# A change to a kernel

A Trainium2 kernel in raw Bass. Each change is traced through the code before it is run; then its result is given, and at the end why.

## The inputs

From the reference program:

~~~python
kernel_name = 'mk_xattn_ffn_d2_seqx_r8_4cc5ed'
~~~

The reference program's inputs, by name, type and shape:

~~~text
x: float32 [32, 128, 128]
ctx_1024: float32 [32, 128, 128]
mask_BxSxS2_ik1: int32 [32, 128, 128]
L0_xattn_Wq: float32 [128, 128]
L0_xattn_Wk: float32 [128, 128]
L0_xattn_Wv: float32 [128, 128]
L0_xattn_Wo: float32 [128, 128]
L0_ffn_W1: float32 [512, 128]
L0_ffn_b1: float32 [512]
L0_ffn_W2: float32 [128, 512]
L0_ffn_b2: float32 [128]
L1_xattn_Wq: float32 [128, 128]
L1_xattn_bq: float32 [128]
L1_xattn_Wk: float32 [32, 128]
L1_xattn_bk: float32 [32]
L1_xattn_Wv: float32 [32, 128]
L1_xattn_bv: float32 [32]
L1_xattn_Wo: float32 [128, 128]
L1_xattn_bo: float32 [128]
L1_xattn_ln_g: float32 [128]
L1_xattn_ln_b: float32 [128]
L1_ffn_wg_red: float32 [16, 128]
L1_ffn_wg: float32 [8, 16]
L1_ffn_w1: float32 [8, 128, 512]
L1_ffn_b1: float32 [8, 512]
L1_ffn_w2: float32 [8, 512, 128]
L1_ffn_b2: float32 [8, 128]
~~~

## The kernel

This version passes the check below. Parts that the changes do not touch are left out, as marked.

~~~python
from contextlib import ExitStack
from functools import partial
import numpy as np
import concourse.bass as bass
from concourse import mybir
ALU = mybir.AluOpType
ACT = mybir.ActivationFunctionType
AX = mybir.AxisListType
F32 = mybir.dt.float32
BF16 = mybir.dt.bfloat16
F16 = mybir.dt.float16
I32 = mybir.dt.int32
B, S, D = 32, 128, 128
# ... lines 14 to 17 left out
EXPERTS, GATE = 8, 16
# ... lines 19 to 21 left out
PAIRS = B // 2
BODY = 6
# ... lines 24 to 26 left out
NB = (B - AHEAD) // BODY
# ... lines 28 to 36 left out
VCOL = 32
HALF = VCOL // 2
# ... lines 39 to 43 left out
SCORE_AT, TOKEN_AT = 2 * D, 2 * D + 1
TOKENS = B * S
BLOCKS = B + EXPERTS - 1
DUMMIES = BLOCKS - B
REGION = TOKENS + 128
TURNS = 3
# ... lines 50 to 55 stand in the diff
def build(nc, a, out):
    ctx = ExitStack()
    with ctx:
        def sb(name, shape, dt=F32):
            return ctx.enter_context(nc.sbuf_tensor(name, shape, dt))
        sems = {}
        def sem(name):
            if name not in sems:
                sems[name] = ctx.enter_context(nc.semaphore(name))
            return sems[name]
        def count(value):
            return max(value, 0) if isinstance(value, int) else value
        SCORE = ctx.enter_context(nc.psum_tensor("score", [128, 2, 512], F32))
        SCORET = ctx.enter_context(nc.psum_tensor("scoreT", [128, 2, 512], F32))
        bank = [SCORE[:, 0, :], SCORE[:, 1, :], SCORET[:, 0, :], SCORET[:, 1, :]]
# ... lines 71 to 75 left out
        QK = bank[6]
# ... lines 77 to 81 left out
        XR = sb("XR", [128, B, RW])
        X = XR[:, :, D:2 * D]
        LX = XR[:, :, D - EXPERTS:2 * D]
        LOGITS = XR[:, :, D - EXPERTS:D]
# ... lines 86 to 114 left out
        rank = sb("rank", [128, EXPERTS])
        ctxT = [sb(f"ctxT{i}", [128, PAIR]) for i in range(3)]
        adj = [sb(f"adj{i}", [128, 2, 128], I32) for i in range(3)]
        mask = sb("mask", [128, BODY, 128], BF16)
        swapped = sb("swapped", [128, BODY, 128], BF16)
# ... lines 120 to 135 left out
        Vc = sb("Vc", [128, BODY, HEADS * VCOL])
# ... lines 137 to 145 left out
        omv = sb("omv", [128, BODY, 2])
        orstd = sb("orstd", [128, BODY])
# ... lines 148 to 172 left out
        lg = sb("lg", [128, MOST, EXPERTS])
        ex = sb("ex", [128, MOST, EXPERTS])
        cand = sb("cand", [128, MOST, EXPERTS])
        product = sb("product", [128, MOST, EXPERTS])
        chosen = sb("chosen", [128, MOST, EXPERTS], F16)
        both = sb("both", [128, EXPERTS], F16)
        sums = sb("sums", [128, EXPERTS], F16)
        regions = sb("regions", [128, EXPERTS])
        top = sb("top", [128, 3, B])
# ... lines 182 to 185 left out
        nothing = blank[:, 0, 0:PAIR // 2].bitcast(BF16)
# ... lines 187 to 192 left out
        before = sb("before", [128, 128], F16)
# ... lines 194 to 202 left out
        other_loads = [
# ... lines 204 to 209 left out
            (F1b[:], a["F1b"]), (WGR[:], a["WGR"]), (rank[:], a["rank"].partition_broadcast(128)),
# ... lines 211 to 223 left out
        def p_slot(L, k, half):
            return (2 * (L * B + k % BODY) + half) % SLOTS_OF_P
# ... lines 226 to 228 left out
        body = {}
        def run(step, t):
            body["i"] = t // BODY
            step(t, t % BODY)
        def run_early(step, p):
            if isinstance(p, int) and p >= PAIRS - EARLY:
                run(step, p - (PAIRS - EARLY) - AHEAD)
        def body_loop(eng, step, first=-AHEAD, before=None, end=B + 3, nb=NB):
            for t in range(first, BODY):
# ... lines 238 to 240 left out
            with eng.Fori(1, nb) as i:
                body["i"] = i
                for j in range(BODY):
                    step(i * BODY + j, j)
            for t in range(nb * BODY, end):
# ... lines 246 to 248 left out
        def body_steps(step, first, end, before=None):
# ... lines 250 to 264 left out
        def is_batch(t):
            return not isinstance(t, int) or 0 <= t < B
        def is_pair(p):
            return not isinstance(p, int) or 0 <= p < PAIRS
        def pair(k):
            return body["i"] * (BODY // 2) + k // 2
        def turn(k):
            return k // 2 % 3
        def unit_of(tile):
            return next(n for n, (_, end) in enumerate(UNITS) if tile < end)
        def turns(k):
            return body["i"] + k // BODY + 1
# ... lines 277 to 281 left out
        def _(sp):
# ... lines 283 to 288 left out
            def attention(L):
                T0, P0 = L * B, L * PAIRS
                n_kv = (HEADS, KV1)[L]
                def known(value):
                    return value if isinstance(value, int) else sp.snap(value)
# ... lines 294 to 305 left out
                def stack_free(p):
                    read = 4 * P0 if L and isinstance(p, int) and p < 3 else known(4 * (p + P0 - 2))
# ... lines 308 to 332 left out
                def swap_mask(k):
                    p, b = pair(k), turn(k)
                    if is_pair(p):
                        slots = slice(k % BODY, k % BODY + 2)
# ... lines 337 to 374 left out
            sp.dma_start(rows_d[0:DUMMIES * 128, 0:2 * D].rearrange("(n p) w -> p n w", p=128),
                         zero.unsqueeze(1).broadcast_to([128, DUMMIES, 2 * D])).then_inc(sem("rows_blank"), 16)
# ... lines 377 to 406 left out
        def _(pe):
# ... lines 408 to 412 left out
            def attention(L, folds={}):
# ... lines 414 to 423 left out
                        pe.wait_ge(sem("v_ready"), count((p + P0) - 1))
# ... lines 425 to 427 left out
                def project_q(k, half):
                    p = pair(k)
                    if is_pair(p) and half <= 1 - L:
                        if half == 0:
                            pe.wait_ge(sem("xnT_ready"), p + P0 + 1)
                            if L == 0 and isinstance(p, int) and p == 1:
                                pe.wait_ge(sem("q_rotated"), 2)
                            elif L == 0:
# ... lines 436 to 442 left out
                def base_logits(k):
                    p = pair(k)
                    if is_pair(p):
                        pe.wait_ge(sem("xnT_ready"), p + P0 + 1)
                        pe.wait_ge(sem("k_full"), p + P0)
                        if not isinstance(p, int) or p == 0:
# ... lines 449 to 452 left out
                def project_k(k, half):
                    p, b = pair(k), turn(k)
                    if is_pair(p) and half <= 1 - L:
                        if half == 0:
                            pe.wait_ge(sem(f"ctx_loaded{L}{b}"), 16 * turns(k))
                            if L == 0 and isinstance(p, int) and p == 0:
                                pass
                            elif L == 0:
# ... lines 461 to 464 left out
                        at = SCORE[:, 0, :] if L == 0 and isinstance(p, int) and p == 0 else QK
                        mm = nc.tensor.matmul(at[:, half * PAIR:(half + 1) * PAIR], W0[:, 3, :] if half else WK, ctxT[b][:],
                                              start=True, stop=True)
                        if half == 1 - L:
                            mm.then_inc(sem("k_projected"), 1)
                def project_v(k, t):
                    p, b = pair(k), turn(k)
                    if is_pair(p):
# ... lines 473 to 480 stand in the diff
                        mm.then_inc(sem("v_projected"), 1)
                def halves(a):
                    return slice(a * TILE, (a + 1) * TILE)
                def masks_of_scores(k):
                    for r in range(2):
                        for c in range(2):
                            rows_ = (swapped, mask)[c == r][halves(r), k % BODY, :]
                            nc.tensor.matmul(SCORE[halves(c), r, :].rearrange("p (h n) -> p h n", h=HQ), negI[halves(r), halves(r)],
                                             rows_.unsqueeze(1).broadcast_to([TILE, HQ, 128]),
                                             start=True, stop=False, skip_group_check=True)
                def masks_of_scoresT(k):
                    for c in range(2):
                        for r in range(2):
                            at = r ^ c
                            rows_ = (mask, swapped)[c][halves(r), k % BODY, :]
                            nc.tensor.matmul(SCORET[:, r, :].rearrange("p (h q) -> p h q", h=HQ)[:, :, halves(at)], rows_,
                                             negI[halves(r), halves(r)].unsqueeze(1).broadcast_to([TILE, HQ, TILE]),
                                             start=(c == 0), stop=False, skip_group_check=True)
                def scores(t, half, k):
# ... lines 500 to 508 left out
                    if L:
                        pe.sem_inc(sem("scores_free"), 1)
# ... lines 511 to 543 left out
                def headed_seen(t):
                    if not isinstance(t, int) or t >= 0:
                        pe.wait_ge(sem(f"out_norm{L}"), NORM * t + 2)
                def pv(t, half, k):
# ... lines 548 to 552 left out
                        pe.wait_ge(sem("v_ready"), (pair(k) + P0) + 1)
                    pe.wait_ge(sem("exp_done"), 2 * (t + T0) + half + 1)
                    for r in range(2):
                        c = half * 2 + r
                        for i in range(HQ):
                            at = (packed_head(c, i) if L == 0 else c) * VCOL - r * HALF
                            mm = nc.tensor.matmul(PVOUT[VCOL * i:VCOL * (i + 1), half * 128:(half + 1) * 128],
                                                  Vc[:, k % BODY, at:at + VCOL],
                                                  P32[:, 2 * p_slot(L, k, half) + r, i * 128:(i + 1) * 128],
                                                  start=(r == 0), stop=(r == 1))
                    mm.then_inc(sem("pv_done"), 1)
# ... lines 564 to 569 left out
                def max_transpose(t, k):
                    if L == 0 and (not isinstance(t, int) or t - 3 <= B):
                        pe.wait_ge(sem("attn_added"), count(t - 3))
                    if is_batch(t):
                        if L and isinstance(t, int) and t == 0:
# ... lines 575 to 579 left out
                        if L and isinstance(t, int) and t == 1:
# ... lines 581 to 588 left out
                def qk_read(k):
                    if k % 2 == 0 and is_pair(pair(k + 6)):
                        pe.wait_ge(sem("base_read"), pair(k + 6) + 1)
                    elif k % 2 == 1 and is_pair(pair(k + 5)):
                        pe.wait_ge(sem("k_full"), pair(k + 5) + P0 + 1)
                def out_project(t, k):
                    if is_batch(t):
# ... lines 596 to 599 left out
                            pe.wait_ge(sem("attn_added"), t + T0)
                        pe.wait_ge(sem("outT_ready"), t + T0 + 1)
                        if isinstance(t, int) and t + 2 in folds:
                            folds[t + 2]()
                        mm = nc.tensor.matmul(OUTX if L else OUTP, oT[:], WO, start=True, stop=True)
# ... lines 605 to 612 stand in the diff
                        return
# ... lines 614 to 621 stand in the diff
                        nc.tensor.matmul(RANKS[:, (k + 1) * EXPERTS:m * EXPERTS].rearrange("p (t e) -> p t e", e=EXPERTS), onesh[:],
                                         chosen[:, k:k + 1, :].broadcast_to([128, m - 1 - k, EXPERTS]),
                                         start=False, stop=False, skip_group_check=True)
                    nc.tensor.matmul(flat.rearrange("p (t e) -> p t e", e=EXPERTS), onesh[:],
                                     sums[:].unsqueeze(1).broadcast_to([128, m, EXPERTS]),
                                     start=False, stop=True, skip_group_check=True).then_inc(sem("ranked"), 1)
                def step(t, j):
# ... lines 629 to 642 left out
                    if j % 2 == 0:
                        project_k(j + 6, 0)
                        project_k(j + 6, 1)
                    else:
                        if L:
# ... lines 648 to 655 stand in the diff
                    if is_pair(p):
                        pe.wait_ge(sem("f_xn_ready"), 2 * p + 2)
                        pe.wait_ge(sem("f_xnT_ready"), count(p - 1))
                        for h in range(2):
                            mm = nc.tensor.transpose(bank[b][:, h * S:(h + 1) * S], fxn[:, b, h, :], eye[:])
# ... lines 661 to 679 left out
                def step(p, b):
                    last = isinstance(p, int) and p == PAIRS - 1
                    transposes(p + 2, b)
                    up(p + 1, 1 - b)
                    if not last:
                        run_early(early, p)
                    if isinstance(p, int) and p == 0:
                        pe.wait_ge(sem("attn_added"), B)
                    down(p, b)
                    if last:
# ... lines 690 to 766 left out
        def _(act):
            act.wait_ge(sem("ones_set"), 1)
            nc.scalar.activation(warm[:], ones[:, 0:1], ACT.Exp).then_inc(sem("warm"), 1)
            def attention(L):
# ... lines 771 to 792 left out
                def values(k):
                    p = pair(k)
                    if is_pair(p):
                        n_kv = (HEADS, KV1)[L]
                        src = VAL.rearrange("p (b n) -> p b n", b=2)[:, :, 0:n_kv * DK]
                        j = k % BODY
                        act.wait_ge(sem("v_projected"), p + P0 + 1)
                        act.wait_ge(sem("pv_done"), count(4 * (p + P0) - 8))
                        nc.scalar.copy(Vc[:, j:j + 2, 0:n_kv * VCOL].rearrange("p b (h e) -> p b h e", e=VCOL)[:, :, :, 0:DK],
                                       src.rearrange("p b (h d) -> p b h d", d=DK)).then_inc(sem("v_ready"), 1)
                def exps(t, half, k):
                    if is_batch(t):
                        act.wait_ge(sem("scoresT_ready"), 2 * (t + T0) + half + 1)
                        act.wait_ge(sem("pv_done"), count(2 * (t + T0) + half - 2))
                        at = 2 * p_slot(L, k, half)
                        nc.scalar.activation(P32[:, at:at + 2, :], SCORET[:], ACT.Exp, scale=SCALE).then_inc(sem("exp_done"), 1)
                def evac_outs(t):
                    if is_batch(t):
                        act.wait_ge(sem("pv_done"), 2 * (t + T0) + 2)
# ... lines 812 to 825 left out
                def normalise(k, tiles):
                    p = pair(k)
                    if is_pair(p):
                        if L == 0:
                            group = next(g for g, (_, end) in enumerate(GROUPS) if 2 * p < end) if isinstance(p, int) else len(GROUPS) - 1
# ... lines 831 to 834 left out
                        for i in tiles:
                            x = X[:, 2 * p + i, :] if isinstance(p, int) else X[:, bass.ds(p * 2 + i, 1), :].rearrange("p o d -> p (o d)")
                            at = slice(2 * p + i, 2 * p + i + 1) if isinstance(p, int) else bass.ds(p * 2 + i, 1)
                            nc.scalar.activation(xn[:, i, :], x, ACT.Identity, bias=xsh[:, at], scale=xrs[:, at]
                                                 ).then_inc(sem("xn_ready"), 1)
                def gate_exp(tile):
                    n = unit_of(tile)
                    at = slice(tile, tile + 1)
                    act.wait_ge(sem("m_shifted"), n + 1)
                    act.wait_ge(sem("logits_centred"), n + 1)
                    nc.scalar.activation(ex[:, tile - UNITS[n][0], :], lg[:, tile - UNITS[n][0], :], ACT.Exp, scale=mrstd[:, at]
                                         ).then_inc(sem("gate_exp"), 1)
                def normalise_out(tile):
                    n = unit_of(tile)
                    at = slice(tile, tile + 1)
                    act.wait_ge(sem("m_shifted"), n + 1)
                    act.wait_ge(sem("logits_centred"), n + 1)
                    nc.scalar.activation(XR[:, tile, 0:D], X[:, tile, :], ACT.Identity, bias=mshift[:, at], scale=mrstd[:, at]
# ... lines 853 to 860 left out
                def normals_at(t):
                    late = {30: (22,), 31: (23, 24, 25), 32: (26, 27), 34: (28, 29), 36: (30, 31)}
                    if t in late:
                        return late[t]
# ... lines 865 to 869 left out
                def step(t, j):
# ... lines 871 to 888 left out
                    if isinstance(t, int) and t == -AHEAD:
                        normalise(j + 8, (0, 1))
                    elif L == 0:
# ... lines 892 to 895 left out
                    elif j % 2 == 1:
# ... lines 897 to 960 left out
        def _(pool):
# ... lines 962 to 970 left out
            def rstd_of(name, index, n, mv_, rs_, depth=1):
                pool.wait_ge(sem(name + "_stats"), count(2 * n * (index + 1)))
                pool.wait_ge(sem(name), count(n * (index + 1 - depth)))
                nc.gpsimd.tensor_tensor(rs_, mv_[:, :, 1:2].rearrange("p n o -> p (n o)"), powers[:, 5:5 + n], ALU.add).then_inc(sem(name + "_rstd"), 1)
                pool.wait_ge(sem(name + "_rstd"), 2 * index + 1)
                nc.gpsimd.tensor_tensor(rs_, rs_, powers[:, 0:n], ALU.pow).then_inc(sem(name + "_rstd"), 1)
            def x_shift(name, tiles, n, index):
                nc.gpsimd.tensor_tensor(xsd[:, tiles], xmv[:, tiles, 1], powers[:, 5:6].broadcast_to([128, n]), ALU.add
                                        ).then_inc(sem(name + "_rstd"), 1)
                pool.wait_ge(sem(name + "_rstd"), 3 * index + 1)
                nc.gpsimd.tensor_tensor(xrs[:, tiles], xsd[:, tiles], powers[:, 0:1].broadcast_to([128, n]), ALU.pow
                                        ).then_inc(sem(name + "_rstd"), 1)
                pool.wait_ge(sem(name + "_rstd"), 3 * index + 2)
                nc.gpsimd.tensor_tensor(xsh[:, tiles], xmv[:, tiles, 0], xrs[:, tiles], ALU.mult).then_inc(sem(name + "_rstd"), 1)
                pool.wait_ge(sem(name + "_rstd"), 3 * index + 3)
                nc.gpsimd.tensor_tensor(xsh[:, tiles], zero[:, 0:n], xsh[:, tiles], ALU.subtract).then_inc(sem(name), 2)
            def x_deviation(tiles, index):
                pool.wait_ge(sem("shifted1_rstd"), 3 * index + 2)
                nc.gpsimd.tensor_tensor(xsd[:, tiles], xsd[:, tiles], xrs[:, tiles], ALU.mult).then_inc(sem("x_deviated"), 2)
# ... lines 990 to 993 left out
            def attention(L):
                T0, P0 = L * B, L * PAIRS
                def by_vector(p, which):
                    return L == 0 and which == 1 and isinstance(p, int) and p == 0
                def whole(k, which):
                    p = pair(k)
                    if is_pair(p) and not by_vector(p, which):
# ... lines 1001 to 1003 left out
                        nc.gpsimd.tensor_tensor(full[which][:], rotA[which][:], rotB[which][:], ALU.add).then_inc(sem(f"{nm}_full"), 1)
# ... lines 1005 to 1015 left out
                def split_max(t, k):
                    if is_batch(t):
# ... lines 1018 to 1020 left out
                        nc.gpsimd.tensor_tensor(negp[:, :, 0, :], nm, zero[:, 0:HEADS].rearrange("p (r h) -> p r h", r=2), ALU.add).then_inc(sem("negmax_split"), 1)
# ... lines 1022 to 1026 left out
                def out_rstd(u):
                    if is_pair(u):
                        tiles = slice(2 * u % BODY, 2 * u % BODY + 2)
                        pool.wait_ge(sem("out_norm1"), 8 * u + 8)
                        pool.wait_ge(sem("attn_added"), count(2 * u + 2 + B - BODY))
                        nc.gpsimd.tensor_tensor(orstd[:, tiles], omv[:, tiles, 1], powers[:, 5:7], ALU.add).then_inc(sem("out_rstd"), 1)
                        pool.wait_ge(sem("out_rstd"), 2 * u + 1)
                        nc.gpsimd.tensor_tensor(orstd[:, tiles], orstd[:, tiles], powers[:, 0:2], ALU.pow).then_inc(sem("out_rstd"), 1)
                def add_bias(k):
                    p = pair(k)
                    if is_pair(p):
# ... lines 1038 to 1040 left out
                        nc.gpsimd.tensor_tensor(x, x, bias1[:].unsqueeze(1).broadcast_to([128, 2, EXPERTS + 128]), ALU.add
                                                ).then_inc(sem("x_biased"), 1)
                def mean_rstd(n):
                    tiles = slice(*UNITS[n])
                    m = UNITS[n][1] - UNITS[n][0]
                    rs = mrstd[:, tiles]
                    pool.wait_ge(sem("m_aggregated"), UNITS[n][1])
                    nc.gpsimd.tensor_tensor(rs, mmv[:, tiles, 1], powers[:, 5:6].broadcast_to([128, m]), ALU.add).then_inc(sem("m_rstd"), 1)
# ... lines 1049 to 1057 stand in the diff
                        pool.wait_ge(sem("slots_ready"), n + 1)
                        pool.wait_ge(sem("scored"), n + 1)
                        pool.wait_ge(sem("m_normal"), t + 1)
                        nc.gpsimd.indirect_dma_start(out=rows_d, out_offset=bass.IndirectOffsetOnAxis(ap=sloti[:, t:t + 1], axis=0),
                                                     in_=XR[:, t, :], in_offset=None).then_inc(sem("scattered"), 16)
                def step(t, j):
# ... lines 1064 to 1068 left out
                    if L == 0:
# ... lines 1070 to 1073 left out
                        if isinstance(t, int) and 1 <= t <= 4:
                            x_group(2 + t)
                    if L:
                        if j % 2 == 0:
                            add_bias(j + 4)
                        if t in UNIT_AT:
                            mean_rstd(UNIT_AT[t])
# ... lines 1081 to 1094 left out
            def ffn_bias(p):
                if is_pair(p):
                    pool.wait_ge(sem("f_xn_ready"), 2 * p + 2)
                    x = X[:, 2 * p:2 * p + 2, :] if isinstance(p, int) else X[:, bass.ds(p * 2, 2), :]
                    nc.gpsimd.tensor_tensor(x, x, rowsb[:, 2:3, :].broadcast_to([128, 2, 128]), ALU.add).then_inc(sem("f_biased"), 1)
# ... lines 1100 to 1121 left out
            def step(j, r, turn):
                pool.wait_ge(sem("b_y_ready"), count(j + 1))
                pool.sem_inc(sem("going_out"), 1)
# ... lines 1125 to 1131 left out
        def _(dve):
# ... lines 1133 to 1143 left out
            def norm_stats(name, index, n, src, st_, mv_):
# ... lines 1145 to 1147 left out
                dve.sem_inc(sem("stats_seen"), 1)
                for i in range(n):
                    nc.vector.bn_aggr(mv_[:, i, :], st_[:, i, :]).then_inc(sem(name + "_stats"), 1)
            def norm_apply(name, index, n, src, mv_, rs_, dst):
                dve.wait_ge(sem(name + "_rstd"), count(2 * (index + 1)))
                for i in range(n):
                    nc.vector.tensor_scalar(dst(i), src(i), mv_[:, i, 0:1], rs_[:, i:i + 1], ALU.subtract, ALU.mult
                                            ).then_inc(sem(name), 1)
            def attention(L, folds={}):
# ... lines 1157 to 1159 left out
                def x_of(p):
                    if isinstance(p, int):
                        return lambda i: X[:, 2 * p + i, :]
                    return lambda i: X[:, bass.ds(p * 2 + i, 1), :].rearrange("p o d -> p (o d)")
                def rotate(k, which):
# ... lines 1165 to 1170 left out
                    first_k = L == 0 and which == 1 and isinstance(p, int) and p == 0
                    at = SCORE[:, 0, :] if first_k else QK
                    for tab, dst, off in ((cosT, rotA, 0), (sinT, rotB, PAIR)):
                        ins = nc.vector.tensor_tensor(
                            dst[which][:].rearrange("p (b s) -> p b s", b=2),
                            at[:, off:off + PAIR].rearrange("p (b s) -> p b s", b=2),
                            tab[:].unsqueeze(1).broadcast_to([128, 2, 128]), ALU.mult)
# ... lines 1178 to 1180 left out
                def cut_first_k():
                    h, f, r = pieces[0][:, 3, :], full[1][:], rest[1][:]
                    dve.wait_ge(sem("k_rotated"), 2)
                    nc.vector.tensor_tensor(f, rotA[1][:], rotB[1][:], ALU.add).then_inc(sem("k_full"), 1)
# ... lines 1185 to 1189 left out
                def values(k):
                    p, j = pair(k), k % BODY
                    if is_pair(p):
                        m = n_kv * DK
                        dve.wait_ge(sem("v_projected"), p + P0 + 1)
                        dve.wait_ge(sem("pv_done"), count(4 * (p + P0) - 8))
                        v = Vc[:, j:j + 2, 0:n_kv * VCOL].rearrange("p b (h e) -> p b h e", e=VCOL)[:, :, :, 0:DK]
                        bias = rowsb[:, 0, 0:m].rearrange("p (h d) -> p h d", d=DK).unsqueeze(1).broadcast_to([128, 2, n_kv, DK])
                        src = VAL.rearrange("p (b n) -> p b n", b=2)[:, :, 0:m].rearrange("p b (h d) -> p b h d", d=DK)
                        nc.vector.tensor_tensor(v, src, bias, ALU.add).then_inc(sem("v_ready"), 1)
                def make_mask(t, k):
# ... lines 1201 to 1211 left out
                    nc.vector.scalar_tensor_tensor(mask[:, k % BODY:k % BODY + 2, :], adj[turn(k)][:], 0.0,
                                                   above.unsqueeze(1).broadcast_to([128, 2, 128]), ALU.is_equal, ALU.max
# ... lines 1214 to 1226 left out
                def norm_out(t):
                    if is_batch(t):
                        dve.wait_ge(sem("out_transposed"), count(t + T0))
                        dve.wait_ge(sem(f"out_norm{L}"), NORM * t + 1)
                        nc.vector.tensor_tensor(onorm[:].rearrange("p (h d) -> p h d", d=DK), headed[:, :, 0:DK],
                                                rden[:].unsqueeze(2).broadcast_to([128, HEADS, DK]), ALU.mult).then_inc(sem(f"out_norm{L}"), 1)
                def out_stats(t, k):
                    if is_batch(t):
                        dve.wait_ge(sem(f"out_norm{L}"), NORM * t + 2)
                        dve.wait_ge(sem("out_rstd"), count(2 * (t // 2) - BODY + 2))
                        nc.vector.bn_stats(ostat[:], onorm[:]).then_inc(sem(f"out_norm{L}"), 1)
                        dve.wait_ge(sem(f"out_norm{L}"), NORM * t + 3)
                        dve.sem_inc(sem("stats_seen"), 1)
                        nc.vector.bn_aggr(omv[:, k % BODY, :], ostat[:]).then_inc(sem(f"out_norm{L}"), 1)
                def pair_of(t, k):
                    return t // 2 if isinstance(t, int) else pair(k)
                def add_out(t, k):
                    if is_batch(t):
                        dve.wait_ge(sem("out_projected"), t + T0 + 1)
                        if L == 0:
                            x = X[:, t, :] if isinstance(t, int) else X[:, bass.ds(t, 1), :].rearrange("p o d -> p (o d)")
                            nc.vector.tensor_tensor(x, x, OUTP, ALU.add).then_inc(sem("attn_added"), 1)
                        else:
                            if k % 2 == 1 and is_pair(pair(k + 9)):
                                dve.wait_ge(sem("q_full"), pair(k + 9) + P0 + 1)
                            elif k % 2 == 0 and is_pair(pair(k + 8)):
# ... lines 1253 to 1255 left out
                            nc.vector.scalar_tensor_tensor(LX[:, t, :], OUTX, orstd[:, k % BODY:k % BODY + 1], LX[:, t, :], ALU.mult, ALU.add
                                                           ).then_inc(sem("attn_added"), 1)
                def base_values(k):
                    p = pair(k)
                    if is_pair(p):
                        tiles = slice(2 * p, 2 * p + 2)
# ... lines 1262 to 1264 left out
                        nc.vector.tensor_tensor(LOGITS[:, tiles, :], BASE.rearrange("p (t e) -> p t e", e=EXPERTS),
                                                xsd[:, tiles].unsqueeze(2).broadcast_to([128, 2, EXPERTS]), ALU.mult).then_inc(sem("base_read"), 1)
# ... lines 1267 to 1269 left out
                        nc.vector.bn_stats(mstats[:, t, :], X[:, t, :]).then_inc(sem("m_stats"), 1)
                def aggregate(t):
                    if is_batch(t):
                        dve.wait_ge(sem("m_stats"), t + 1)
                        nc.vector.bn_aggr(mmv[:, t, :], mstats[:, t, :]).then_inc(sem("m_aggregated"), 1)
# ... lines 1275 to 1304 stand in the diff
                    nc.vector.tensor_tensor(sums[:], sums[:], both[:], ALU.add).then_inc(sem("summed"), 1)
                def mean_shift(n):
                    tiles, _ = unit(n)
                    dve.wait_ge(sem("m_rstd"), 2 * n + 2)
                    nc.vector.scalar_tensor_tensor(mshift[:, tiles], mmv[:, tiles, 0], -1.0, mrstd[:, tiles], ALU.mult, ALU.mult
                                                   ).then_inc(sem("m_shifted"), 1)
                def score(n):
                    tiles, m = unit(n)
                    dve.wait_ge(sem("gate_exp"), UNITS[n][1])
                    nc.vector.tensor_reduce(top[:, 2, tiles], ex[:, 0:m], AX.X, ALU.add).then_inc(sem("gate_summed"), 1)
                    dve.wait_ge(sem("gate_summed"), n + 1)
                    nc.vector.reciprocal(XR[:, tiles, SCORE_AT], top[:, 2, tiles]).then_inc(sem("scored"), 1)
                def scored_first(t):
                    return UNIT_AT.get(t - 2) if t > 30 else None
                def scored_last(t):
                    return UNIT_AT.get(t - 3) if t <= 28 else None
                def step0(t, j):
                    if isinstance(t, int) and 0 <= t <= 3:
# ... lines 1323 to 1326 left out
                    else:
                        rotate(j + 5, 1)
                    maxima(t + 2, 1, j + 2)
                    denominators(t - 1)
                    norm_out(t - 1)
                    if isinstance(t, int) and t in folds:
# ... lines 1333 to 1356 stand in the diff
                    out_stats(t - 1, j - 1)
                    if j % 2 == 1:
                        make_mask(t, j + 5)
                    if scored_last(t) is not None:
                        score(scored_last(t))
                step = (step0, step1)[L]
                return step
            def ffn(early):
                def x_of(p):
                    if isinstance(p, int):
# ... lines 1367 to 1375 left out
                def add(p):
                    dve.wait_ge(sem("f_biased"), p + 1)
                    for h in range(2):
                        dve.wait_ge(sem("f_down"), 2 * p + h + 1)
                        x = x_of(p)(h)
                        nc.vector.tensor_tensor(x, x, bank[(4, 7)[h]][:, 0:128], ALU.add).then_inc(sem("f_added"), 1)
# ... lines 1382 to 1388 left out
                def step(p, b):
# ... lines 1390 to 1393 left out
                    add(p)
# ... lines 1395 to 1407 left out
            def end_rows():
                dve.wait_ge(sem("counted"), 1)
                nc.vector.tensor_scalar(ends[:], bank[6][0:1, 0:EXPERTS], 0.0, None, ALU.add).then_inc(sem("ends_ready"), 1)
            def table():
                c = bank[6][:, 0:EXPERTS]
                n = first[:, 1, 0:EXPERTS]
                nc.vector.tensor_scalar(n, c, 63.5, 1.0 / 128, ALU.add, ALU.mult).then_inc(sem("placing"), 1)
                dve.wait_ge(sem("placing"), 1)
                nc.vector.tensor_scalar(n, n, BIG_ROUND, None, ALU.add).then_inc(sem("placing"), 1)
# ... lines 1417 to 1419 left out
                nc.vector.tensor_tensor_scan(first[:, 0, 1:EXPERTS + 1], n, zero[:, 0:EXPERTS], 0.0, ALU.add, ALU.add).then_inc(sem("placing"), 1)
                dve.wait_ge(sem("placing"), 4)
                over = [1, BLOCKS, EXPERTS]
                nc.vector.tensor_tensor(past[:, 0], blk[:].unsqueeze(2).broadcast_to(over),
                                        first[0:1, 0, 1:EXPERTS + 1].unsqueeze(1).broadcast_to(over), ALU.is_ge).then_inc(sem("placing"), 1)
                nc.vector.scalar_tensor_tensor(first[0:1, 2, 0:EXPERTS], rank[0:1, :], float(REGION), zero[0:1, 0:EXPERTS],
                                               ALU.mult, ALU.add).then_inc(sem("placing"), 1)
                dve.wait_ge(sem("placing"), 6)
                nc.vector.scalar_tensor_tensor(first[0:1, 2, 0:EXPERTS], first[0:1, 0, 0:EXPERTS], -128.0, first[0:1, 2, 0:EXPERTS],
                                               ALU.mult, ALU.add).then_inc(sem("placing"), 1)
                nc.vector.tensor_reduce(place[:, 0, :], past[:, 0], AX.X, ALU.add).then_inc(sem("placing"), 1)
# ... lines 1431 to 1434 left out
                nc.vector.tensor_tensor(past[:, 1], past[:, 0], steps[:].unsqueeze(1).broadcast_to(over), ALU.mult).then_inc(sem("placing"), 1)
                dve.wait_ge(sem("placing"), 11)
                nc.vector.tensor_reduce(place[:, 1, :], past[:, 1], AX.X, ALU.add).then_inc(sem("placing"), 1)
                dve.wait_ge(sem("placing"), 12)
                nc.vector.scalar_tensor_tensor(place[:, 2, :], blk[:], 128.0, place[:, 1, :], ALU.mult, ALU.add).then_inc(sem("placing"), 1)
                dve.wait_ge(sem("placing"), 13)
                nc.vector.tensor_scalar(base[:], place[:, 2, :], float(EXPERTS * REGION), None, ALU.add).then_inc(sem("expert_ready"), 1)
            def experts():
# ... lines 1443 to 1446 left out
                def step(j, r, turn):
# ... lines 1448 to 1450 left out
                    if 0 <= j < BLOCKS:
# ... lines 1452 to 1456 left out
                        nc.vector.scalar_tensor_tensor(XB[r][:, 0:D], b2e[r], XB[r][:, SCORE_AT - D:SCORE_AT - D + 1],
                                                       XB[r][:, 0:D], ALU.mult, ALU.add).then_inc(sem("b_biased"), 1)
                    read_expert(j + 3)
                    if 0 <= j < BLOCKS:
                        dve.wait_ge(sem("b_biased"), count(j + 1))
                        dve.wait_ge(sem("b_down"), count(j + 1))
                        nc.vector.scalar_tensor_tensor(by[r][:, 0:D], bank[4 + r][:, 0:D], XB[r][:, SCORE_AT - D:SCORE_AT - D + 1],
                                                       XB[r][:, 0:D], ALU.mult, ALU.add).then_inc(sem("b_y_ready"), 1)
# ... lines 1465 to 1490 left out
            def sum_weights():
                dve.wait_ge(sem("weights_loaded"), LOADED)
                for i, w in enumerate(FW):
                    nc.vector.tensor_reduce(qred[:, i:i + 1], w, AX.X, ALU.add, apply_absolute_value=True).then_inc(sem("abs_summed"), 1)
            def mean_abs():
                dve.wait_ge(sem("abs_total"), 1)
                nc.vector.tensor_scalar(qgam[:], SUMS, 1.0 / (FF * D), 1e-5, ALU.mult, ALU.add).then_inc(sem("mean_abs"), 1)
                dve.wait_ge(sem("mean_abs"), 1)
                nc.vector.reciprocal(qred[:], qgam[:]).then_inc(sem("mean_abs"), 1)
            def quantize(i):
                w = FW[i]
                dve.wait_ge(sem("mean_abs"), 2)
                nc.vector.tensor_scalar(w, w, qred[:, i:i + 1], 1.0, ALU.mult, ALU.min).then_inc(sem(f"quant{i}"), 1)
                dve.wait_ge(sem(f"quant{i}"), 1)
                nc.vector.tensor_scalar(w, w, -1.0, BIG_ROUND, ALU.max, ALU.add).then_inc(sem(f"quant{i}"), 1)
                dve.wait_ge(sem(f"quant{i}"), 2)
                nc.vector.tensor_scalar(w, w, BIG_ROUND, None, ALU.subtract).then_inc(sem("quantized"), 1)
            def gate_square():
                sum_weights()
                nc.vector.tensor_tensor(wgs[:, 0, :], wgr[:], wgr[:], ALU.mult).then_inc(sem("gate_unit"), 1)
                dve.wait_ge(sem("gate_unit"), 1)
                nc.vector.tensor_reduce(wgn[:, 0:1], wgs[:, 0, :], AX.X, ALU.add).then_inc(sem("gate_unit"), 1)
            def gate_unit():
# ... lines 1514 to 1519 left out
                nc.vector.tensor_scalar(wgs[:, 1, :], wgr[:], wgn[:, 0:1], None, ALU.mult).then_inc(sem("gate_unit"), 1)
# ... lines 1521 to 1525 left out
            def gate_plain():
                dve.wait_ge(sem("gate_joined"), 1)
                nc.vector.tensor_copy(Wcp[:], FOLD[:, 0:EXPERTS]).then_inc(sem("gate_plain"), 1)
                nc.vector.tensor_scalar(lnb[:], ones[:], cols[:, 3:4], None, ALU.mult).then_inc(sem("ln_scaled"), 1)
                nc.vector.tensor_scalar(bob[:], ones[:], cols[:, 4:5], None, ALU.mult).then_inc(sem("ln_scaled"), 1)
            def gate_centred():
                dve.wait_ge(sem("gate_plain"), 1)
                dve.wait_ge(sem("gate_total"), 1)
                nc.vector.scalar_tensor_tensor(Wc[:], FOLD[:, 0:EXPERTS], -1.0 / D, Wcp[:], ALU.mult, ALU.add).then_inc(sem("gate_centred"), 1)
            def scale_norm():
# ... lines 1536 to 1538 left out
                nc.vector.tensor_scalar(W1G[:], W1X[:], cols[:, 2:3], None, ALU.mult).then_inc(sem("ln_scaled"), 1)
            def fold_bias():
                dve.wait_ge(sem("ln_summed"), 1)
                nc.vector.tensor_tensor(bias1[:, EXPERTS:], FOLD[:, EXPERTS:], rowsb[:, 1, :], ALU.add).then_inc(sem("ln_folded"), 1)
                nc.vector.tensor_copy(bias1[:, 0:EXPERTS], FOLD[:, 0:EXPERTS]).then_inc(sem("ln_folded"), 1)
            def fold_norm():
                dve.wait_ge(sem("ln_summed"), 2)
                nc.vector.scalar_tensor_tensor(W1X[:], FOLD, -1.0 / D, W1G[:], ALU.mult, ALU.add).then_inc(sem("ln_folded"), 1)
# ... lines 1547 to 1552 stand in the diff
            body_loop(dve, step, START, {-3: partial(x_group, 2), B - 8: gate_square, B - 2: partial(begin, 0),
                                         B - 1: partial(begin, 1), B: partial(begin, 2), B + 1: regions_set})
            every()
            dve.wait_ge(sem("regions_set"), 2)
            body_steps(early, EARLY - AHEAD, LAST, {B + 5: end_rows})
# ... lines 1558 to 1579 left out
def kernel(**inputs):
# ... lines 1581 to 1583 left out
    g = {k: np.asarray(v) for k, v in inputs.items()}
# ... lines 1585 to 1600 left out
    arrays = {
# ... lines 1602 to 1612 left out
        "rank": (EXPERTS - np.arange(EXPERTS)).astype(np.float32),
# ... lines 1614 to 1623 left out
    for name, v in arrays.items():
# ... lines 1625 to 1631 left out
~~~

## The check

Each version is built for the chip and then run in the instruction-level simulator with its race detector on. The run must end, and the outputs must be finite and agree with the reference within bounds. A version can fail by a data race, a semaphore race, a deadlock, NaN or inf, wrong values, a read of memory that it has not written, or a refusal by the build. The simulator fills memory that was never written with NaN and refuses most reads of bytes that still belong to an earlier tile. The race detector takes semaphore waits and drains, with what follows from them, as order. Queue order serves between TensorE's matmuls and transposes, except in the row-tile case below; on another engine it does not order a compute instruction's write after an earlier compute instruction's read, whatever the distance. It also counts as data races, when nothing orders them, two engines on one PSUM bank and 32-partition quadrant, reads included; two matmuls from different row tiles of one tiling mode into one bank and quadrant; and two Pool instructions in which different Q7 cores both read or both write the same 16 partitions, the cores being counted from each operand's start partition. A wait on an engine's compute instruction covers its earlier compute instructions. Most reads of SBUF or PSUM bytes last written under another tensor's name are refused, padding included.

## Change 1, to the kernel above

~~~diff
--- before.py
+++ after.py
@@ -50,6 +50,8 @@
 SLOTS_OF_P = 3
 UNITS = ((0, 6), (6, 12), (12, 18), (18, 22), (22, 26), (26, 28), (28, 30), (30, 32))
 UNIT_AT = {end + 3: n for n, (_, end) in enumerate(UNITS)}
+SPREAD, HALF_SPREAD = 3, 4
+PICKED_AT = {at + (2 if n < SPREAD else 1 if n < HALF_SPREAD else 0): n for at, n in UNIT_AT.items()}
 MOST = max(end - lo for lo, end in UNITS)
 LAST = B + 6
 BIG_ROUND = 12582912.0
@@ -473,8 +475,8 @@
                         pe.wait_ge(sem("v_ready"), count(p + P0))
                         if is_pair(p + 1):
                             pe.wait_ge(sem("xnT_ready"), p + P0 + 2)
-                        if L and ranked_at(t - 1, (k - 5) % BODY) is not None:
-                            pe.wait_ge(sem("ranks_read"), ranked_at(t - 1, (k - 5) % BODY) + 1)
+                        if L and ranked_in(t, (k - 4) % BODY) is not None:
+                            pe.wait_ge(sem("ranks_read"), ranked_in(t, (k - 4) % BODY) + 2)
                         for h in range(2):
                             o = VAL[:, h * 128:h * 128 + m]
                             mm = nc.tensor.matmul(o, ctxT[b][:, h * S:(h + 1) * S], WV, start=True, stop=True)
@@ -605,8 +607,12 @@
                         mm.then_inc(sem("out_projected"), 1)
                 def ranked_at(t, j):
                     if isinstance(t, int):
-                        return UNIT_AT.get(t)
-                    return body["i"] - 1 if j == 3 else None
+                        return PICKED_AT.get(t)
+                    return body["i"] - 1 if j == 5 else None
+                def ranked_in(t, j):
+                    if isinstance(t, int):
+                        return PICKED_AT.get(t - 1)
+                    return body["i"] - 2 if j == 0 else None
                 def ranks(t, j):
                     n = ranked_at(t, j)
                     if n is None:
@@ -614,8 +620,7 @@
                     m = UNITS[n][1] - UNITS[n][0] if isinstance(n, int) else MOST
                     flat = RANKS[:, 0:m * EXPERTS]
                     pe.wait_ge(sem("chosen_ready"), n + 1)
-                    if not isinstance(n, int) or n:
-                        pe.wait_ge(sem("ranks_read"), n)
+                    pe.wait_ge(sem("ranks_read"), n + 1)
                     nc.tensor.matmul(flat, before[:], chosen[:, 0:m, :].rearrange("p t e -> p (t e)"),
                                      start=True, stop=False, skip_group_check=True)
                     for k in range(m - 1):
@@ -648,8 +653,8 @@
                             base_logits(j + 7)
                         project_q(j + 7, 0)
                         project_q(j + 7, 1)
-                        if L:
-                            ranks(t, j)
+                    if L:
+                        ranks(t, j)
                 return step
             def ffn(early):
                 def transposes(p, b):
@@ -1049,9 +1054,9 @@
                     pool.wait_ge(sem("m_rstd"), 2 * n + 1)
                     nc.gpsimd.tensor_tensor(rs, rs, powers[:, 0:1].broadcast_to([128, m]), ALU.pow).then_inc(sem("m_rstd"), 1)
                 def scattered_at(t):
-                    late = {28: (15, 16), 29: (17, 18), 30: (19, 20), 31: (21, 22), 32: (23, 24, 25), 33: (26, 27), 35: (28, 29),
+                    late = {27: (13, 14), 28: (15, 16), 29: (17, 18), 30: (19, 20), 31: (21, 22), 32: (23, 24, 25), 33: (26, 27), 35: (28, 29),
                             37: (30, 31)}
-                    return late.get(t, (t - 13,) if t < 28 else ())
+                    return late.get(t, (t - 14,) if t < 27 else ())
                 def scatter(t):
                     if is_batch(t):
                         n = unit_of(t)
@@ -1275,30 +1280,40 @@
                 def unit(n):
                     lo, end = UNITS[n]
                     return slice(lo, end), end - lo
-                def choose(n):
+                def per(n):
+                    return [128, unit(n)[1], EXPERTS]
+                def ranked(n):
+                    return rank[:].unsqueeze(1).broadcast_to(per(n))
+                def centre(n):
                     tiles, m = unit(n)
-                    per = [128, m, EXPERTS]
-                    ranked = rank[:].unsqueeze(1).broadcast_to(per)
                     dve.wait_ge(sem("attn_added"), UNITS[n][1] + T0)
                     nc.vector.tensor_reduce(top[:, 0, tiles], LOGITS[:, tiles, :], AX.X, ALU.max, negate=True).then_inc(sem("topped"), 1)
                     dve.wait_ge(sem("topped"), 3 * n + 1)
-                    nc.vector.tensor_tensor(lg[:, 0:m], LOGITS[:, tiles, :], top[:, 0, tiles].unsqueeze(2).broadcast_to(per), ALU.add
+                    nc.vector.tensor_tensor(lg[:, 0:m], LOGITS[:, tiles, :], top[:, 0, tiles].unsqueeze(2).broadcast_to(per(n)), ALU.add
                                             ).then_inc(sem("logits_centred"), 1)
+                def best(n):
+                    _, m = unit(n)
                     dve.wait_ge(sem("logits_centred"), n + 1)
-                    nc.vector.scalar_tensor_tensor(cand[:, 0:m], lg[:, 0:m], 0.0, ranked, ALU.is_ge, ALU.mult).then_inc(sem("topped"), 1)
+                    nc.vector.scalar_tensor_tensor(cand[:, 0:m], lg[:, 0:m], 0.0, ranked(n), ALU.is_ge, ALU.mult).then_inc(sem("topped"), 1)
+                def pick(n):
+                    tiles, m = unit(n)
                     dve.wait_ge(sem("topped"), 3 * n + 2)
                     nc.vector.tensor_reduce(top[:, 1, tiles], cand[:, 0:m], AX.X, ALU.max).then_inc(sem("topped"), 1)
                     dve.wait_ge(sem("topped"), 3 * n + 3)
-                    nc.vector.tensor_tensor(chosen[:, 0:m], ranked, top[:, 1, tiles].unsqueeze(2).broadcast_to(per), ALU.is_equal
+                    nc.vector.tensor_tensor(chosen[:, 0:m], ranked(n), top[:, 1, tiles].unsqueeze(2).broadcast_to(per(n)), ALU.is_equal
                                             ).then_inc(sem("chosen_ready"), 1)
-                def place_of(n):
-                    tiles, m = unit(n)
+                def read_ranks(n):
+                    _, m = unit(n)
                     dve.wait_ge(sem("ranked"), n + 1)
                     nc.vector.tensor_tensor(product[:, 0:m], RANKS[:, 0:m * EXPERTS].rearrange("p (t e) -> p t e", e=EXPERTS), chosen[:, 0:m],
                                             ALU.mult).then_inc(sem("ranks_read"), 1)
+                def count_chosen(n):
+                    _, m = unit(n)
                     with nc.allow_low_precision("counts are exact"):
                         nc.vector.tensor_reduce(both[:], chosen[:, 0:m].rearrange("p t e -> p e t"), AX.X, ALU.add).then_inc(sem("summed"), 1)
-                    dve.wait_ge(sem("ranks_read"), n + 1)
+                def slots_of(n):
+                    tiles, m = unit(n)
+                    dve.wait_ge(sem("ranks_read"), n + 2)
                     with nc.allow_low_precision("row numbers are exact"):
                         nc.vector.tensor_reduce(sloti[:, tiles], product[:, 0:m], AX.X, ALU.add).then_inc(sem("slots_ready"), 1)
                     dve.wait_ge(sem("summed"), 2 * n + 1)
@@ -1333,24 +1348,42 @@
                         dve.wait_ge(sem("out_projected"), t - 1)
                         folds[t]()
                     add_out(t - 2, j - 2)
+                def at_front(t):
+                    for at, n in UNIT_AT.items():
+                        if n < SPREAD:
+                            if t == at + 3:
+                                read_ranks(n)
+                        elif t == at + (2 if n < HALF_SPREAD else 1):
+                            read_ranks(n)
+                            count_chosen(n)
+                            slots_of(n)
+                def in_gap(t):
+                    for at, n in UNIT_AT.items():
+                        if t == at:
+                            centre(n)
+                        if t == at + (1 if n < HALF_SPREAD else 0):
+                            best(n)
+                        if t == at + (2 if n < SPREAD else 1 if n < HALF_SPREAD else 0):
+                            pick(n)
+                        if n < SPREAD and t == at + 3:
+                            count_chosen(n)
+                        if n < SPREAD and t == at + 4:
+                            slots_of(n)
+                        if t == at + 1:
+                            mean_shift(n)
                 def step1(t, j):
-                    now, last = UNIT_AT.get(t), UNIT_AT.get(t - 1)
                     if j % 2 == 1:
                         values(j + 3)
                     if scored_first(t) is not None:
                         score(scored_first(t))
-                    if last is not None:
-                        place_of(last)
+                    at_front(t)
                     maxima(t + 2, 0, j + 2)
                     add_out(t - 3, j - 3)
                     aggregate(t - 4)
                     tile_stats(t - 3)
                     if j % 2 == 0:
                         base_values(j + 6)
-                    if now is not None:
-                        choose(now)
-                    if last is not None:
-                        mean_shift(last)
+                    in_gap(t)
                     maxima(t + 2, 1, j + 2)
                     denominators(t - 1)
                     norm_out(t - 1)
@@ -1547,6 +1580,7 @@
             def regions_set():
                 begin(3)
                 nc.vector.tensor_scalar(regions[:], rank[:], float(REGION // 128), None, ALU.mult).then_inc(sem("regions_set"), 1)
+                dve.sem_inc(sem("ranks_read"), 1)
                 nc.vector.tensor_scalar(sums[:], rank[:], float(REGION // 128), None, ALU.mult).then_inc(sem("regions_set"), 1)
             early = attention(1)
             begin, every = ffn(early)
~~~

### Trace

1. The hunks, in order.
- Constants: `SPREAD`, `HALF_SPREAD`, `PICKED_AT`.
- `project_v`: the `ranks_read` wait now comes from `ranked_in` with value n + 2; it guards PSUM `VAL`.
- `ranked_at` / `ranked_in`: step at which TensorE ranks a unit, and the step after it.
- `ranks`: waits `ranks_read` n + 1 always; reads `chosen`, `sums`, writes PSUM `RANKS`.
- PE `step`: `ranks(t, j)` moves out of the odd branch and runs on every j.
- `scattered_at`: one step later for early tiles.
- `choose` and `place_of` split into `centre`, `best`, `pick`, `read_ranks`, `count_chosen`, `slots_of`; buffers `lg`, `cand`, `chosen`, `product`, `both`, `sums`, `top`, `sloti`.
- `at_front`, `in_gap`, `step1`: their new places.
- `regions_set`: `dve.sem_inc(sem("ranks_read"), 1)`.

2. The tables. `UNIT_AT` is {9:0, 15:1, 21:2, 25:3, 29:4, 31:5, 33:6, 35:7}. `PICKED_AT` adds 2 for units 0 to 2, 1 for unit 3, 0 after: {11:0, 17:1, 23:2, 26:3, 29:4, 31:5, 33:6, 35:7}. In a rolled loop, j == 5 and i = 1, 2, 3 give t = 11, 17, 23 and n = i - 1 = 0, 1, 2, matching. `ranked_in` at j == 0 is t = 6i and n = i - 2; t = 12, 18, 24 give 0, 1, 2 (24 by the table if unrolled). At i = 1, n = -1 and the wait is for 1, already met by the extra increment. The indices agree.

3. Does the offset of `ranks_read` balance? The extra increment comes in `regions_set` in the first layer (hook B + 1). Then `ranks(0)` waits 1, `read_ranks(0)` makes it 2, `slots_of(0)` waits 2, `ranks(1)` waits 2, and so on. The first read waits `ranked` 1, which follows PE's wait for 1, so the increments are ordered by the chain. Closed: no semaphore race and no shortage here.

4. Vector reuse. `pick` waits `topped` 3n+2 and 3n+3, so Vector's own `lg` and `cand` reads end before the next unit. `slots_of` waits `ranks_read` n + 2 and `summed` 2n+1, so the reads of `chosen` are over before the next `pick`. At t = 25 `in_gap` iterates in unit order: `slots_of(2)`, then `centre(3)`. `sums` for unit 2 is updated at 25; `pick(3)` at 26 increments `chosen_ready`, and a wait on it covers earlier Vector instructions, so TensorE sees the new `sums`. `product` is rewritten by `read_ranks(n+1)` only after `ranked`, hence after `chosen_ready` n + 2 and the earlier `slots_of(n)`. `mean_shift` still runs at at + 1, and `score(3)` at 28 precedes `centre(4)` at 29. Closed.

5. Scatter. Tile 0 goes at Pool step 14, after slots at Vector step 13; tile 12 at 26, after 25; steps 27 and 28 take 13, 14 and 15, 16. Every tile appears once, and each waits `slots_ready` n + 1. Closed.

6. Deadlock at the early units? For unit 0 the ranking is at the end of PE step 11, the read at the front of Vector step 12, and `project_v` at PE step 12 waits for it. The old phase was 9, 10, 10: the same odd/even shape, two steps later. `pick(0)` stands in the gap of Vector step 11, where `choose` stood in step 9. Nothing new is waited for in a circle.

7. Which steps call `project_v`? The call itself is left out. Its old test used `ranked_at(t - 1, (k - 5) % BODY)`, and the rolled hit was j == 3 for the previous step, so `project_v` runs on even j with k = j + 4. At t = 26, j = 2, k = 6, and `pair(6)` = 4·3 + 3 = 15, the last pair. At t = 28 the pair is 16 and `is_pair` is false. So the last `VAL` write is at PE step 26.

8. Who reads that `VAL`? Vector's `values(j + 3)` runs on odd j. At t = 27, j = 3, k = 6, p = 15. It waits `v_projected` for p + P0 + 1 = 32 and then runs `nc.vector.tensor_tensor(v, src, bias, ALU.add)` with `src` in `VAL`. For odd-step rankings, this read stands at the front of the same Vector step as the pick, so `chosen_ready` covers it. At t = 23, for example, `values` for pair 13 precedes `pick(2)`.

9. Unit 3 is different: is its ranking at an even step, between the `VAL` write and its read? `PICKED_AT[26]` = 3, and moving `ranks(t, j)` out of the `else` lets j = 2 reach it. PE step 26 issues `project_v` for pair 15, then at the end `ranks(26, 2)`. That waits `chosen_ready` 4, from `pick(3)` in the gap of Vector step 26, and `ranks_read` 4, from `read_ranks(2)` at Vector step 24. Both come before the front of Vector step 27, where `VAL` of pair 15 is read. Neither wait covers `v_ready` 32.

10. Do `RANKS` and `VAL` share a bank? The declarations are left out. The kernel itself makes `project_v` wait for `ranks_read` before writing `VAL`, and `project_v` touches nothing else that this semaphore could protect; that points to one bank. The old schedule kept the pair apart in both directions: the ranking at 25 came after the `VAL` read at Vector step 25, and `project_v` at 26 waited for the ranks to be read. The new schedule keeps only the second direction, and only for t - 1.

11. Could another PE wait in step 26 supply the order? The printed `pv` waits `v_ready` for its own pair, which for tiles near 26 is about pair 13, not 15. `project_v` waits only for the previous pair, `count(p + P0)` = 31. The other printed waits, on `exp_done`, `outT_ready`, `out_norm` and `attn_added`, concern tiles before that point. Some lines of the PE step are left out, so this is not fully closed; nothing printed supplies the order. The Trainium skill's PSUM page states that a TensorE write and a VectorE read in one bank and 32-partition quadrant at once raise a collision, even on disjoint columns. The `start=True` matmul of `ranks` covers all 128 partitions, as does the Vector read.

12. Other units: 4 to 7 rank at 29 to 35, after the last `VAL` read at Vector step 27, with `chosen_ready` behind it. Their reads come at the front of steps 30, 32, 34 and 36, and the next ranking waits `ranks_read`. No further conflict.

13. Weighing. Counts, indices, scatter times and Vector reuse close. The unit 3 ranking at step 26 meets the pair-15 `VAL` read of Vector step 27 with no printed wait between them. The forecast is a data race on a PSUM bank; what is left open is the hidden bank layout and the hidden PE waits.

Verdict before the run: it fails with a data race (chance of passing: 23 in 100).

### Result

The version failed with a data race.

~~~text
PsumBankConflict: PSUM bank conflict (core 0): DVE READ(bank5) and the earlier PE WRITE(bank5) both use PSUM bank 5, partitions 0-31, and nothing orders them: the earlier instruction is PE instruction #3777 and engine DVE is only synchronized with PE instructions through #3772.
Prior Instruction I-5321 :  PE Matmult out=[dt.float32@bank5_set+448:[[512, 128], [1, 32]]] in=[dt.float16@sums_set:[[8, 128], [0, 4], [1, 8]], dt.float16@onesh_set:[[128, 128], [1, 128]]] start_tensor_calc=False stop_tensor_calc=True tile_size=(128, 128) tile_position=(0, 0)  update:S[ranked]++1
Current Instruction I-13580 : DVE TensorTensor wait:S[pv_done]>=116 out=[dt.float32@Vc_set:[[3072, 128], [512, 2], [32, 4], [1, 8]]] in=[dt.float32@bank5_set+256:[[512, 128], [128, 2], [1, 32]], dt.float32@rowsb_set:[[384, 128], [0, 2], [1, 32]]] op=AluOpType.add  update:S[v_ready]++1
~~~

## Trying a fix

Steps 8 to 11 found it. `pv_done` 116 is 4*(15+16)-8, so the DVE read is `values` of pair 15 at step 27. The four-tile matmul with `sums` on `bank5` is the unit 3 ranking of step 26. Picking and ranking at step 27 places that read before `chosen_ready`.

~~~diff
--- before.py
+++ after.py
@@ -52,5 +52,5 @@
 UNIT_AT = {end + 3: n for n, (_, end) in enumerate(UNITS)}
 SPREAD, HALF_SPREAD = 3, 4
-PICKED_AT = {at + (2 if n < SPREAD else 1 if n < HALF_SPREAD else 0): n for at, n in UNIT_AT.items()}
+PICKED_AT = {at + (2 if n < HALF_SPREAD else 0): n for at, n in UNIT_AT.items()}
 MOST = max(end - lo for lo, end in UNITS)
 LAST = B + 6
@@ -1354,5 +1354,5 @@
                             if t == at + 3:
                                 read_ranks(n)
-                        elif t == at + (2 if n < HALF_SPREAD else 1):
+                        elif t == at + (3 if n < HALF_SPREAD else 1):
                             read_ranks(n)
                             count_chosen(n)
@@ -1364,5 +1364,5 @@
                         if t == at + (1 if n < HALF_SPREAD else 0):
                             best(n)
-                        if t == at + (2 if n < SPREAD else 1 if n < HALF_SPREAD else 0):
+                        if t == at + (2 if n < HALF_SPREAD else 0):
                             pick(n)
                         if n < SPREAD and t == at + 3:
~~~

`pick(3)` now follows the pair 15 read within Vector step 27, so the existing `chosen_ready` wait at PE step 27 orders the bank. Unit 3 is read at step 28, before unit 4 reuses `chosen` and `product` at steps 29 and 30, and before Pool scatters tile 18 at step 29. All counts stay the same. A second fault in left-out lines remains the main risk. Chance of passing: 86 in 100.

The patched version passed the check.

The run confirms that moving unit 3's pick and ranking to step 27 orders the pair: it cures the fault, though the patched version was not run on a chip. It moves the end of unit 3 one step later: its slots come at Vector step 28, against 27 in change 1 and 26 before it. The three hunks were run together, so none is proven alone. Another mend, not run here, would be a wait for `v_ready` in `ranks` that covers the pair 15 read.

## Why change 1 failed

The Trainium skill's PSUM page gives the rule that decides the case: a TensorE write and a VectorE read of one bank and quadrant at once raise `PSUM_COLLISION`, disjoint columns included, and readers mostly get wrong data. So the fault is one that the chip can meet too, if the two accesses overlap in time. Before the change, the ranking came at odd steps, after `values` of the same step through `chosen_ready`.

The trace in hindsight. The forecast was right. Step 9 decided it; steps 7 and 8 gave the pair, 15.

Step 10 is false where it says "The new schedule keeps only the second direction": for the rankings at 11, 17 and 23, `chosen_ready` still follows `values` of the same step, as step 8 had it; only unit 3 loses the first direction.

Step 10 inferred the shared bank from a wait, its declaration being left out, and step 11 left hidden PE waits open. The message settles both: bank 5 for both operands, and no order between them. Step 7's k = j + 4 for `project_v` was also inferred; the Vector read's wait confirms its pair, not that k itself.

To carry over. When a change moves a TensorE write to PSUM to another step of a pipeline, look for every access by another engine to the same bank and 32-partition quadrant. Each one needs an order: for example, the access is, or comes before, a compute instruction of its engine whose signal the write waits for, or a wait on the write comes before the access.
